# A change to a kernel

A Trainium2 kernel in raw Bass. Each change is traced through the code before it is run; then its result is given, and at the end why.

## The inputs

From the reference program:

~~~python
kernel_name = 'mk_flamingo_gated_d4_seqx_r8_1d4021'
~~~

The reference program's inputs, by name, type and shape:

~~~text
x: float32 [8, 256, 128]
ctx_1024: float32 [8, 256, 128]
mask_BxS2_if0: int32 [8, 256]
g_xattn: float32 [4]
g_ffn: float32 [4]
L0_ffn_ew: float32 [6, 3]
L0_ffn_act_w: float32 [6]
L0_ffn_We: float32 [20, 128, 128]
L0_ffn_be: float32 [20, 128]
L0_ffn_Wq: float32 [6, 128, 128]
L0_ffn_Wk: float32 [6, 128, 128]
L0_ffn_Wv: float32 [6, 128, 128]
L0_ffn_Wo: float32 [6, 128, 128]
L0_ffn_ln_g: float32 [128]
L0_ffn_ln_b: float32 [128]
L1_xattn_ln_gamma: float32 [128]
L1_xattn_ln_beta: float32 [128]
L1_xattn_w_q: float32 [128, 1024]
L1_xattn_w_kv: float32 [128, 2048]
L1_xattn_w_out: float32 [1024, 128]
L1_xattn_b_out: float32 [128]
L1_xattn_gate: float32 [1]
L1_ffn_clip_x: float32 [1]
L1_ffn_clip_down: float32 [1]
L1_ffn_w_gate: float32 [352, 128]
L1_ffn_w_up: float32 [352, 128]
L1_ffn_w_down: float32 [128, 352]
L2_xattn_W: float32 [128, 128]
L2_xattn_b: float32 [128]
L2_ffn_w1: float32 [512, 128]
L2_ffn_b1: float32 [512]
L2_ffn_w2: float32 [128, 512]
L2_ffn_b2: float32 [128]
L3_xattn_Wq: float32 [128, 128]
L3_xattn_bq: float32 [128]
L3_xattn_Wk: float32 [128, 128]
L3_xattn_bk: float32 [128]
L3_xattn_Wv: float32 [128, 128]
L3_xattn_bv: float32 [128]
L3_xattn_Wo: float32 [128, 128]
L3_xattn_bo: float32 [128]
L3_ffn_r1_w: float32 [64, 134]
L3_ffn_r1_b: float32 [64]
L3_ffn_r2_w: float32 [32, 64]
L3_ffn_w_up: float32 [32, 512, 128]
L3_ffn_w_down: float32 [32, 128, 256]
L3_ffn_a_up: float32 [16, 256, 128]
L3_ffn_a_down: float32 [16, 128, 128]
~~~

## The kernel

This version passes the check below. Parts that the changes do not touch are left out, as marked.

~~~python
from contextlib import ExitStack
import numpy as np
import concourse.bass as bass
from concourse import mybir
from concourse.alu_op_type import AluOpType as ALU
F32 = mybir.dt.float32
BF16 = mybir.dt.bfloat16
F32R = mybir.dt.float32r
U32 = mybir.dt.uint32
I32 = mybir.dt.int32
ACT = mybir.ActivationFunctionType
AX = mybir.AxisListType.X
RMAX = bass.bass_isa.ReduceOp.max
ds = bass.ds
P = 128
B, S, D = 8, 256, 128
NT = B * S // P
# ... lines 18 to 21 left out
class Heads:
# ... lines 23 to 25 left out
        self.halves = self.H // 8
# ... lines 27 to 30 left out
        self.top = self.pad + 1
        self.end = self.pad + 3
        self.scale = float(dh) ** -0.5
        self.pairs = self.H // 2
    def events(self):
        pairs, last = self.pairs, self.halves - 1
        out = [("K", 0, 0), ("K", 0, 1), ("T", 0, 0), ("T", 0, 1)]
        for s in range(B + 1):
            a, b, more = s < B, s >= 1, s + 1 < B
            for j in range(pairs):
                if j == pairs - 1 and more:
                    out += [("K", s + 1, 0), ("K", s + 1, 1)]
                if a:
                    out.append(("A", s, j))
                if j < pairs - 1 and b:
# ... lines 46 to 53 stand in the diff
                    out.append(("X", s - 1, 1))
                if a and j == pairs // 2:
                    out.append(("X", s, 0))
                if j == 1 and s >= 2:
                    out.append(("R", s - 2, last))
                if b and last and j == 5:
                    out.append(("R", s - 1, 0))
                if j == pairs - 2 and more:
                    out += [("T", s + 1, 0), ("T", s + 1, 1)]
        return out + [("R", B - 1, last)]
def flamingo(nc, T, out):
    with ExitStack() as ctx:
        def sb(name, shape, dt=F32, scope=ctx):
            return scope.enter_context(nc.sbuf_tensor(name, shape, dt))
        sems = {}
        def sem(name):
            if name not in sems:
                sems[name] = ctx.enter_context(nc.semaphore(name))
            return sems[name]
        banks = ctx.enter_context(nc.psum_tensor("bank", [P, 8, 512], F32))
        bank = [banks[:, i, :] for i in range(8)]
        bank16 = [b.bitcast(BF16) for b in bank]
        ident = sb("ident", [P, P])
        identb = sb("identb", [P, P], BF16)
# ... lines 78 to 80 left out
        ones = sb("ones", [P, P])
        gates = sb("gates", [P, 8])
        X = sb("X", [P, NT, D])
        Qf = sb("Qf", [P, NT, D])
        Kf = sb("Kf", [P, NT, D])
        V = sb("V", [P, NT * 16 * 32])
        OT = sb("OT", [P, 2, S])
        O = sb("O", [P, NT, D])
        Qst = sb("Qst", [P, 2, 2, 8, P], BF16)
        Kst = sb("Kst", [P, 2, 8, P], BF16)
# ... lines 91 to 98 stand in the diff
        st1 = sb("st1", [P, 256])
        st2 = sb("st2", [P, 256])
        st3 = sb("st3", [P, 256])
        stage_done = sem("stage_done")
        dma_in = sem("dma_in")
        dma_out = sem("dma_out")
        full = {"A": sem("full_act"), "D": sem("full_dve")}
        evac = {"A": sem("evac_act"), "D": sem("evac_dve")}
        ln_ask, ln_answer = sem("ln_ask"), sem("ln_answer")
        dve_chain, act_chain, pool_chain = sem("dve_chain"), sem("act_chain"), sem("pool_chain")
        q_split, k_split = sem("q_split"), sem("k_split")
        tpT_full, tpT_free = sem("tpT_full"), sem("tpT_free")
        tpK_full, tpK_free = sem("tpK_full"), sem("tpK_free")
        tpX_full, tpX_free = sem("tpX_full"), sem("tpX_free")
        sm_full, max_done, max_in = sem("sm_full"), sem("max_done"), sem("max_in")
        st_full, exp_done, pv_done, norm_done = sem("st_full"), sem("exp_done"), sem("pv_done"), sem("norm_done")
        ot_free, rt_full = sem("ot_free"), sem("rt_full")
        mean_ask, mean_full = sem("mean_ask"), sem("mean_full")
        class Seat:
# ... lines 118 to 124 left out
            def count(self, name, k=1):
                self.n[name] = self.n.get(name, 0) + k
                return self.n[name]
            def link(self, ins):
                self.links += 1
                ins.then_inc(self.chain, 1)
                self.eng.wait_ge(self.chain, self.links)
            def barrier(self):
                self.barriers += 1
                self.eng.drain().then_inc(stage_done, 1)
# ... lines 135 to 176 left out
        def bc(ap, shape):
            return ap.to_broadcast(shape)
# ... lines 179 to 193 left out
        def stack_fill(g, L, pad_bias=None):
# ... lines 195 to 202 left out
        def att_pool(g, L, base, pad=None, early=False):
# ... lines 204 to 207 left out
            for n in range(B):
                par = n % 2
                q = Qf[:, 2 * n:2 * n + 2, :].rearrange("p t (h d) -> p (t h) d", d=L.dh).unsqueeze(2)
                k = Kf[:, 2 * n:2 * n + 2, :].rearrange("p t (h d) -> p (t h) d", d=L.dh).unsqueeze(2)
                A = stack(Qst[:, par], L)[:, :, 0:L.pad].rearrange("p h (s d) -> p h s d", d=L.dh)
# ... lines 213 to 235 left out
        def att_steps(step):
            for s in range(-1, B):
                step(s, s % 2, s + 1 < B, s >= 0)
        def att_pe(p, L, base):
            pe = p.eng
            Nb, Pb, Ub = base["N"], base["P"], base["U"]
            Va = v_view(L)
# ... lines 243 to 246 left out
            def turning(kind, n, i):
                k = len(jobs)
                if k >= 3:
# ... lines 250 to 256 left out
                    else:
                        pe.wait_ge(norm_done, 2 * (Ub + L.halves * m + o + 1))
# ... lines 259 to 264 left out
            def mask_a(g):
                if g > 0:
                    pe.wait_ge(max_done, g)
                for t in range(2):
                    c = t * S + t * P
                    for x in range(2):
                        pe.matmul(bank[x][:, c:c + P], identb[:, :], cmask[:, 0, :], start=(t == 0), stop=False,
                                  skip_group_check=True)
            def mask_b(g):
                if g > 0:
                    pe.wait_ge(exp_done, g)
# ... lines 276 to 280 left out
            for e, (kind, n, i) in enumerate(events):
# ... lines 282 to 289 left out
                if kind == "A":
# ... lines 291 to 295 left out
                    for t in range(2):
                        w = P if (L.causal and t == 0) else S
                        for x in range(2):
                            rs, u = rows(2 * i + x, L.pad + 1)
# ... lines 300 to 303 left out
                elif kind == "B":
                    if i % (L.pairs // 2) == 0:
                        pe.wait_ge(tpX_free, 2 * (Nb + n) + i // (L.pairs // 2) + 1)
                    if not L.causal and g > 0:
                        pe.wait_ge(exp_done, g)
                    for t in range(2):
                        q0 = P if (L.causal and t == 1) else 0
                        for x in range(2):
                            rs, u = rows(2 * i + x, L.end)
                            last = pe.matmul(bank[2 + x][:, t * S:t * S + S - q0], KT[rs, n % 2, u, t * P:(t + 1) * P],
                                             QpT[rs, u, q0:S], start=(not L.causal and t == 0), stop=True,
# ... lines 315 to 333 stand in the diff
                    b = turning(kind, n, i)
                    pe.wait_ge(ot_free, u + 1)
                    for t in range(2):
                        for k in range(2):
                            last = pe.transpose(bank[b][:, (2 * t + k) * P:(2 * t + k + 1) * P],
                                                OT[:, k, t * P:(t + 1) * P], ident[:, :])
                    last.then_inc(rt_full, 1)
                elif kind == "T":
# ... lines 342 to 353 left out
            turns = [e for e in L.events() if e[0] in "TKXR"]
            return {e: 5 + k % 3 for k, e in enumerate(turns)}
        def att_act(a, L, base):
            act = a.eng
            Nb, Pb, Ub = base["N"], base["P"], base["U"]
            place = turn_bank(L)
            w = 3 * P if L.causal else 2 * S
# ... lines 361 to 373 stand in the diff
                    act.copy(QT[:, n % 2, :, i * P:(i + 1) * P],
                             bank16[place[kind, n, i]].rearrange("p (u q) -> p u q", u=8)).then_inc(tpT_free, 1)
                elif kind == "X":
                    act.wait_ge(tpX_full, 2 * (Nb + n) + i + 1)
                    act.copy(QpT[:, 4 * i:4 * i + 4, :],
                             bank16[place[kind, n, i]].rearrange("p (u q) -> p u q", u=4)).then_inc(tpX_free, 1)
        def att_dve(v, L, base):
            d = v.eng
            Nb, Pb, Ub = base["N"], base["P"], base["U"]
            place = turn_bank(L)
            for kind, n, i in L.events():
                if kind == "K":
                    d.wait_ge(tpK_full, 2 * (Nb + n) + i + 1)
                    d.tensor_copy(KT[:, n % 2, :, i * P:(i + 1) * P],
                                  bank16[place[kind, n, i]].rearrange("p (u q) -> p u q", u=8)).then_inc(tpK_free, 1)
                elif kind == "A":
# ... lines 390 to 392 left out
                    if L.causal:
                        d.tensor_reduce(Mx[:, 0, hs], banks[:, 0:2, 0:P], AX, ALU.max)
                        d.tensor_reduce(Mx[:, 1, hs], banks[:, 0:2, S:2 * S], AX, ALU.max).then_inc(max_done, 1)
                    else:
                        d.tensor_reduce(Mx[:, :, hs].rearrange("p t h -> p h t"),
                                        banks[:, 0:2, :].rearrange("p h (t k) -> p h t k", t=2),
                                        AX, ALU.max).then_inc(max_done, 1)
                    if (i + 1) % (L.pairs // 2) == 0:
# ... lines 401 to 406 left out
                        d.tensor_scalar(St[:, :, :, L.top:L.top + 1], m, -1.0, None, ALU.mult).then_inc(max_in, 1)
                        d.wait_ge(max_in, c + 1)
                        d.scalar_tensor_tensor(out=St[:, :, :, L.top + 1:L.end], in0=m, scalar=-1.0,
                                               in1=St[:, :, :, L.top:L.top + 1], op0=ALU.mult,
                                               op1=ALU.subtract).then_inc(max_in, 1)
                elif kind == "R":
# ... lines 413 to 418 left out
                    d.reciprocal(R, o[:, :, :, L.dh:L.dh + 1]).then_inc(norm_done, 1)
                    d.wait_ge(norm_done, 2 * u + 1)
                    y = O[:, 2 * n:2 * n + 2, 8 * L.dh * i:8 * L.dh * (i + 1)]
                    d.tensor_tensor(y.rearrange("p t (x d) -> p t x d", d=L.dh), o[:, :, :, 0:L.dh],
                                    bc(R, [P, 2, 8, L.dh]), ALU.mult).then_inc(norm_done, 1)
        attentions = [Heads(8, True)] + [Heads(16, False)] * 6 + [Heads(8, True), Heads(8, False)]
        bases, nb_, pb_, ub_ = [], 0, 0, 0
        for L in attentions:
            bases.append({"N": nb_, "P": pb_, "U": ub_})
            nb_, pb_, ub_ = nb_ + B, pb_ + B * L.pairs, ub_ + B * L.halves
# ... lines 429 to 453 left out
        def loaded(seat, n):
            seat.eng.wait_ge(dma_in, 16 * seat.count("in", n))
# ... lines 456 to 574 left out
                return seat.eng.copy(o, b) if me == "A" else seat.eng.tensor_copy(o, b)
# ... lines 576 to 583 left out
        def put_v(seat, me, L):
            def put(c, b):
                o = v_view(L)[:, 4 * c:4 * c + 4, :, 0:L.dh].rearrange("p t h d -> p (t h) d")
                i = b.rearrange("p (x d) -> p x d", d=L.dh)
                return seat.eng.copy(o, i) if me == "A" else seat.eng.tensor_copy(o, i)
            return put
        def flat(t):
            return t[:, :, :].rearrange("p t c -> p (t c)")
        s1 = ExitStack()
        nodes = sb("nodes", [P, 6, B * S], scope=s1)
# ... lines 594 to 600 stand in the diff
        actw = sb("actw", [P, 6], scope=s1)
        lng = sb("lng", [P, 2, D], scope=s1)
        s1.close()
        NODES, edge = [], 0
        for c in range(6):
            nsrc = min(c + 1, 5)
            src = c - nsrc
            NODES.append(((edge + nsrc - 1, c), (edge, src + 1), (edge + nsrc // 2, src + nsrc // 2 + 1)))
            edge += nsrc
        def row_bc(name, n):
            return T[name].rearrange("(a n) -> a n", a=1).to_broadcast([P, n])
        qk_ready = sem("qk_ready")
        def l0f_sp(s):
            e = s.eng
            for dst, src in ((We[:], T["L0_ffn_We"].rearrange("e i o -> i e o")),
# ... lines 616 to 624 left out
                e.dma_start(dst, src).then_inc(dma_in, 16)
# ... lines 626 to 662 left out
        def l0f_empty(seat, me, c, second):
            if not second:
# ... lines 665 to 669 left out
                seat.eng.drain().then_inc(qk_ready, 1)
# ... lines 671 to 694 left out
        def l0f_dve(v):
# ... lines 696 to 716 left out
            v.link(d.scalar_tensor_tensor(out=X[:], in0=Qf[:], scalar=gates[:, 4:5], in1=X[:],
                                          op0=ALU.mult, op1=ALU.add))
        def l0f_end(seat):
            seat.barrier()
        H1, DH1 = 16, 64
        s2 = ExitStack()
        xnT = sb("xnT", [P, B * S], scope=s2)
# ... lines 724 to 767 stand in the diff
                             (w_out[:], T["L1_xattn_w_out"].rearrange("(c p) o -> p c o", p=P)),
# ... lines 769 to 955 stand in the diff
                self.gated, self.fb, self.names, self.gate = gated, fb, names, gate
                self.F = 4 * fb
                self.nw = 2 if gated else 1
        QUANTS = [Quant(True, 88, ("L1_ffn_w_gate", "L1_ffn_w_up", "L1_ffn_w_down"), 5),
                  Quant(False, P, ("L2_ffn_w1", None, "L2_ffn_w2"), 6)]
        assert QUANTS[0].F == 352 and QUANTS[1].F == 512
# ... lines 962 to 985 left out
        all_ask, all_done = sem("all_ask"), sem("all_done")
        def ffn_sp(s, Q, lay):
            e = s.eng
            for dst, src in lay:
                e.dma_start(dst, src).then_inc(dma_in, 16)
# ... lines 991 to 1002 left out
        def ffn_pool(g, Q):
# ... lines 1004 to 1006 left out
            for k in range(2):
                g.eng.wait_ge(all_ask, g.count("all"))
# ... lines 1009 to 1027 left out
        def ffn_dve(v, Q):
            d = v.eng
            fb, F, nw = Q.fb, Q.F, Q.nw
            lo, hi = (-128.0, 127.0) if Q.gated else (0.0, 255.0)
            top = {"apply_absolute_value": Q.gated}
# ... lines 1033 to 1043 left out
            W = w1[0:fb, 0:nw].rearrange("p a k d -> p (a k) d")
# ... lines 1045 to 1114 left out
            cp = seat.eng.copy if me == "A" else seat.eng.tensor_copy
# ... lines 1116 to 1125 left out
        def ffn_pe(p, Q):
# ... lines 1127 to 1155 left out
            for i in range(1 if Q.gated else 2):
                last = pe.matmul(b[:, i * P:(i + 1) * P], ones[:, :], diag[:, i], start=True, stop=True,
                                 skip_group_check=True)
            if Q.gated:
                last = pe.matmul(b[:, P:2 * P], ones[:, :], diag[:, 0], start=True, stop=True,
                                 skip_group_check=True)
# ... lines 1162 to 1170 left out
        def ffn_act(a, Q):
# ... lines 1172 to 1181 left out
            for c in range(4):
                for k in range(4):
                    i = 4 * c + k
                    b = a.take("A", "A")
                    if Q.gated:
                        if i >= 2:
                            act.wait_ge(evac["D"], a.emptied["D"] - 1)
                        act.activation(gact[0:fb, i % 2, :], bank[b][0:fb, :], ACT.Silu,
                                       scale=sw1[0:fb, 0, k:k + 1]).then_inc(evac["A"], 1)
                        a.take("D", "A")
                    else:
                        act.activation(hT[:, k, c * 512:(c + 1) * 512], bank[b][:, :], ACT.Relu,
                                       scale=sw1[:, 0, k:k + 1], bias=b1c[:, k:k + 1]).then_inc(evac["A"], 1)
# ... lines 1195 to 1200 left out
        ctxT = sb("ctxT", [P, B * S], scope=s4)
# ... lines 1202 to 1259 left out
        ln_ready, v_blank = sem("ln_ready"), sem("v_blank")
        def x_dve(v, k):
# ... lines 1262 to 1265 left out
            if k == 3:
                d.drain().then_inc(ln_ready, 1)
# ... lines 1268 to 1290 left out
            def onto_x(c, b):
                x = X[:, 4 * c:4 * c + 4, :]
                return d.scalar_tensor_tensor(out=x, in0=b.rearrange("p (t c) -> p t c", t=4), scalar=g, in1=x,
                                              op0=ALU.mult, op1=ALU.add)
            empty(v, "D", onto_x, who="DDDD")
            v.barrier()
        E, G, CAP, HID = 32, 16, 80, 64
        assert CAP == int(1.25 * B * S / E)
        NTOK = B * S
        s5 = ExitStack()
# ... lines 1301 to 1307 stand in the diff
        iotaE = sb("iotaE", [P, E], scope=s5)
        iotaT = V[:, 0:NTOK]
        pr = sb("pr", [P, NT, E], scope=s5)
        hit = sb("hit", [P, 2, NT, E], scope=s5)
        t8 = sb("t8", [P, NT, 8], scope=s5)
        i8 = sb("i8", [P, NT, 8], U32, scope=s5)
        i2 = sb("i2", [P, 2, NT], scope=s5)
# ... lines 1315 to 1335 left out
        m_xt_full, m_xt_free = sem("m_xt_full"), sem("m_xt_free")
        m_up_full, m_sil, m_h = sem("m_up_full"), sem("m_sil"), sem("m_h")
        m_y_full, m_yb, m_sel, m_comb = sem("m_y_full"), sem("m_yb"), sem("m_sel"), sem("m_comb")
        m_w = [sem("m_w_even"), sem("m_w_odd")]
        m_g = [sem(f"m_gathered{i}") for i in range(4)]
        m_chain = sem("m_chain")
        xg_out = sem("xg_out")
# ... lines 1343 to 1347 left out
        def moe_sp(s):
            e = s.eng
            for dst, src in moe_loads():
                e.dma_start(dst, src).then_inc(dma_in, 16)
            s.count("in", 6)
            def load_group(g, par):
                for dst, src in ((Wup[:, par], T["L3_upT"][ds(g, 1)].rearrange("a p e j -> p (a e) j")),
# ... lines 1355 to 1358 left out
                    e.dma_start(dst, src).then_inc(m_w[par], 16)
# ... lines 1360 to 1386 left out
        def moe_pe(p):
# ... lines 1388 to 1426 left out
            def up(e, u, par):
# ... lines 1428 to 1432 left out
                for k in range(6):
                    w = (Wup[:, par, q, k * P:(k + 1) * P] if k < 2 else Aup[:, par, 0:P] if k == 2 else
                         Wup[:, par, q, (k - 1) * P:k * P] if k < 5 else Aup[:, par, P:2 * P])
                    last = pe.matmul(o[:, k * CAP:(k + 1) * CAP], w, xeT[:, q, :], start=True, stop=True,
                                     skip_group_check=True)
# ... lines 1438 to 1456 left out
            def step(e, u, par, first=False, left=4):
                down(e, u, par)
                if left > 1:
                    up(e + 1, (u + 1) % 4, ((u + 1) % 4) // 2)
                if left > 2:
                    turn(e + 2, (u + 2) % 4)
                combine(e, u, first, left == 1)
# ... lines 1464 to 1521 left out
        def moe_dve(v):
# ... lines 1523 to 1557 left out
                    d.tensor_copy(stT[0:7, c * 512:(c + 1) * 512], bank[b][0:7, :]).then_inc(evac["D"], 1)
# ... lines 1559 to 1565 left out
            d.tensor_tensor(pr[:], lg, bc(m.unsqueeze(2), she), ALU.subtract).then_inc(evac["D"], 1)
# ... lines 1567 to 1579 left out
            for k in range(2):
                last = d.tensor_tensor(hit[:, k], bc(iotaE[:].unsqueeze(1), she),
# ... lines 1582 to 1594 left out
                    d.tensor_copy(sc[:, 0, c * 512:(c + 1) * 512], bank[b][0:E, :]).then_inc(evac["D"], 1)
# ... lines 1596 to 1608 left out
            d.tensor_copy(sloti[:], slot[:, 1]).then_inc(evac["D"], 1)
# ... lines 1610 to 1639 left out
            def step(e, u, end=False):
                back(e, u)
                if not end:
                    front(e + 1, (u + 1) % 4)
                    choose(e + 1, (u + 1) % 4)
# ... lines 1645 to 1771 left out
    arrays, T = {}, {}
    for name, a in laid.items():
        arrays[f"in_{name}"] = a
        T[name] = nc.dram_tensor(f"in_{name}", a.shape, _mybir.dt.from_np(a.dtype), kind="ExternalInput").ap()
# ... lines 1776 to 1781 left out
~~~

## The check

Each version is built for the chip and then run in the instruction-level simulator with its race detector on. The run must end, and the outputs must be finite and agree with the reference within bounds. A version can fail by a data race, a semaphore race, a deadlock, NaN or inf, wrong values, a read of memory that it has not written, or a refusal by the build. The simulator fills memory that was never written with NaN and refuses most reads of bytes that still belong to an earlier tile.

## Change 1, to the kernel above

~~~diff
--- before.py
+++ after.py
@@ -46,8 +46,8 @@
                     out.append(("B", s - 1, j + 1))
                 elif j == pairs - 1 and a:
                     out.append(("B", s, 0))
-                if b:
-                    out.append(("V", s - 1, j))
+                if b and j % 2 == 1:
+                    out.append(("V", s - 1, j // 2))
                     if j % 4 == 3:
                         out.append(("O", s - 1, j // 4))
                 if b and j == 0:
@@ -91,8 +91,8 @@
         QT = sb("QT", [P, 2, 8, S], BF16)
         KT = sb("KT", [P, 2, 8, S], BF16)
         QpT = sb("QpT", [P, 8, S], BF16)
-        Pt = sb("Pt", [P, 4, 512])
-        Pp = Pt[:].rearrange("p (y i) c -> p y i c", y=2)
+        Pt = sb("Pt", [P, 8, 512])
+        Pp = Pt[:].rearrange("p (y i) c -> p y i c", y=4)
         Mx = sb("Mx", [P, 2, 16])
         Rden = sb("Rden", [P, 2, 16])
         rest = sb("rest", [P, 2 * S])
@@ -315,19 +315,18 @@
                                              skip_group_check=True)
                     last.then_inc(st_full, 1)
                 elif kind == "V":
-                    pe.wait_ge(exp_done, g + 1)
-                    u = Ub + L.halves * n + i // 4
-                    if i % 4 == 0 and u > 0:
+                    f = Pb + L.pairs * n + 2 * i
+                    pe.wait_ge(exp_done, f + 2)
+                    u = Ub + L.halves * n + i // 2
+                    if i % 2 == 0 and u > 0:
                         pe.wait_ge(ot_free, u)
+                    c = S * (i % 2)
                     for k in range(2):
                         q0 = P if (L.causal and k == 1) else 0
-                        for x in range(2):
-                            h = 2 * i + x
-                            r = slice(32 * (h % 4), 32 * (h % 4) + 32)
-                            c = S * (h % 8 // 4)
-                            last = pe.matmul(bank[4][r, c + q0:c + S], Va[:, 2 * n + k, h, :],
-                                             Pp[:, g % 2, x, k * S:k * S + S - q0], start=(k == 0), stop=(k == 1),
-                                             skip_group_check=True)
+                        for x in range(4):
+                            last = pe.matmul(bank[4][32 * x:32 * x + 32, c + q0:c + S], Va[:, 2 * n + k, 4 * i + x, :],
+                                             Pp[:, (f + x // 2) % 4, x % 2, k * S:k * S + S - q0], start=(k == 0),
+                                             stop=(k == 1), skip_group_check=True)
                     last.then_inc(pv_done, 1)
                 elif kind == "R":
                     u = Ub + L.halves * n + i
@@ -361,13 +360,13 @@
             for kind, n, i in L.events():
                 g = Pb + L.pairs * n + i
                 if kind == "O":
-                    act.wait_ge(pv_done, Pb + L.pairs * n + 4 * (i + 1))
+                    act.wait_ge(pv_done, (Pb + L.pairs * n) // 2 + 2 * (i + 1))
                     act.copy(OT[:].rearrange("p k q -> p (k q)"), bank[4]).then_inc(ot_free, 1)
                 elif kind == "B":
                     act.wait_ge(st_full, g + 1)
-                    if g >= 2:
-                        act.wait_ge(pv_done, g - 1)
-                    act.activation(Pp[:, g % 2, :, 0:w], banks[:, 2:4, 0:w], ACT.Exp,
+                    if g >= 4:
+                        act.wait_ge(pv_done, g // 2 - 1)
+                    act.activation(Pp[:, g % 4, :, 0:w], banks[:, 2:4, 0:w], ACT.Exp,
                                    scale=L.scale).then_inc(exp_done, 1)
                 elif kind == "T":
                     act.wait_ge(tpT_full, 2 * (Nb + n) + i + 1)
@@ -594,7 +593,7 @@
         qcol = sb("qcol", [P, B * S], scope=s1)
         tcol = sb("tcol", [P, B * S], scope=s1)
         We = sb("We", [P, 20, D], scope=s1)
-        Wn = sb("Wn", [P, 4, 6, D], scope=s1)
+        Wn = V[:, NT * 8 * 32:NT * 8 * 32 + 24 * D].rearrange("p (k c o) -> p k c o", k=4, c=6)
         beT = sb("beT", [P, 20], scope=s1)
         ew = sb("ew", [P, 18], scope=s1)
         ewbe = sb("ewbe", [P, 18], scope=s1)
@@ -724,44 +723,55 @@
         w_q = sb("w_q", [P, H1 * DH1], scope=s2)
         w_kv = sb("w_kv", [P, 2 * H1 * DH1], scope=s2)
         w_out = sb("w_out", [P, 8, D], scope=s2)
-        ctxb = sb("ctxb", [P, 2, S], scope=s2)
-        qk = sb("qk", [P, 2, 8, 2 * S], scope=s2)
-        qkb = sb("qkb", [P, 2, 2 * S], BF16, scope=s2)
-        Vb = V[:, :].rearrange("p (a k h e) -> p a k h e", a=2, k=2, h=H1)
-        AnT = sb("AnT", [P, 8, S], scope=s2)
-        Esel = sb("Esel", [32, H1, P], BF16, scope=s2)
-        NM = sb("NM", [P, 2, 2, H1], BF16, scope=s2)
-        NMT = sb("NMT", [32, S], BF16, scope=s2)
+        qk_hi = sb("qk_hi", [P, 2, 4, 2 * S], F32R, scope=s2)
+        qk_lo = sb("qk_lo", [P, 2, 4, 2 * S], F32R, scope=s2)
+        AnT = sb("AnT", [P, 2, 8, S], scope=s2)
+        outT = sb("outT", [P, S], scope=s2)
+        Esel = sb("Esel", [P, 8, P], BF16, scope=s2)
+        NM = sb("NM", [P, 2, P], BF16, scope=s2)
+        NMT = sb("NMT", [P, S], BF16, scope=s2)
         gb = sb("gb", [P, 2], scope=s2)
         brow = sb("brow", [P, D], scope=s2)
         g1 = sb("g1", [P, 1], scope=s2)
         s2.close()
-        assert nb_ == 9 * B
-        prep_full, prep_act, prep_dve = sem("prep_full"), sem("prep_act"), sem("prep_dve")
-        vch_full, vch_free, nm_full, nm_free = sem("vch_full"), sem("vch_free"), sem("nm_full"), sem("nm_free")
-        eo_full, eo_free = sem("eo_full"), sem("eo_free")
-        ctx_in = [sem("ctx_in_even"), sem("ctx_in_odd")]
-        nmax_in, pair_done = sem("nmax_in"), sem("pair_done")
+        ctxA = Kf[:].rearrange("p t c -> p (t c)")
+        Vr = V[:].rearrange("p (u k h d) -> p u k h d", u=8, k=2, h=8)
+        NMr = NM[:].rearrange("p t (r c) -> p t r c", r=2)
+        UNITS = 2 * B
+        p_full, hi_done, lo_done = sem("p_full"), sem("hi_done"), sem("lo_done")
+        vch_full, vch_free = sem("vch_full"), sem("vch_free")
+        nm_in, nm_full, nm_free = sem("nm_in"), sem("nm_full"), sem("nm_free")
         l1_sm, l1_max, l1_st, l1_exp, l1_pv = sem("l1_sm"), sem("l1_max"), sem("l1_st"), sem("l1_exp"), sem("l1_pv")
-        def order1(a, b):
-            out = [("N", 0)] if b else []
-            for j in range(8):
+        pair_done = sem("pair_done")
+        eo_full, eo_copy, et_full, eo_free = sem("eo_full"), sem("eo_copy"), sem("et_full"), sem("eo_free")
+        def order1():
+            out = [("V", 0, 0), ("V", 0, 1), ("V", 1, 0), ("V", 1, 1)]
+            for u in range(-1, UNITS):
+                a, b = u + 1 < UNITS, u >= 0
+                for j in range(4):
+                    if a:
+                        out.append(("P", u + 1, j))
+                        if j > 0:
+                            out.append(("A", u + 1, j - 1))
+                    if b:
+                        out.append(("B", u, j))
+                        if j > 0:
+                            out.append(("W", u, j - 1))
+                    if b and j >= 2:
+                        out.append(("G", u, j - 2))
+                    elif u >= 1 and j == 0:
+                        out.append(("G", u - 1, 3))
+                    if u >= 2 and u % 2 == 0 and j >= 2:
+                        out.append(("E" if j == 2 else "T", u // 2 - 1, 0))
                 if a:
-                    out.append(("P", j))
-                    if j % 2 == 0:
-                        out.append(("V", j // 2))
-                for i in range(2):
-                    if b:
-                        out.append(("B", 2 * j + i))
-                    if a and j > 0:
-                        out.append(("A", 2 * j - 2 + i))
-            if b:
-                out.append(("B", 16))
-            if a:
-                out += [("A", 14), ("A", 15), ("M", 0)]
-            if b:
-                out.append(("E", 0))
-            return out
+                    out.append(("A", u + 1, 3))
+                if b:
+                    out += [("W", u, 3), ("G", u, 2)]
+                if b and u + 2 < UNITS:
+                    out += [("V", u + 2, 0), ("V", u + 2, 1)]
+                if a:
+                    out.append(("N", u + 1, 0))
+            return out + [("G", UNITS - 1, 3), ("E", B - 1, 0), ("T", B - 1, 0)]
         def l1x_sp(s):
             e = s.eng
             for dst, src in ((w_q[:], T["L1_xattn_w_q"]), (w_kv[:], T["L1_xattn_w_kv"]),
@@ -769,187 +779,190 @@
                              (gb[:, 0:1], T["L1_xattn_ln_gamma"].rearrange("(p a) -> p a", a=1)),
                              (gb[:, 1:2], T["L1_xattn_ln_beta"].rearrange("(p a) -> p a", a=1)),
                              (brow[:], row_bc("L1_xattn_b_out", D)),
-                             (g1[:], row_bc("L1_xattn_gate", 1))):
+                             (g1[:], row_bc("L1_xattn_gate", 1)), (ctxA, T["ctxT"])):
                 e.dma_start(dst, src).then_inc(dma_in, 16)
-            s.count("in", 7)
+            s.count("in", 8)
             s.barrier()
-            for b in range(B):
-                if b >= 2:
-                    e.wait_ge(prep_full, 8 * (b - 1))
-                    e.wait_ge(vch_full, 4 * (b - 1))
-                e.dma_start(ctxb[:, b % 2], T["ctxT"][:, b * S:(b + 1) * S]).then_inc(ctx_in[b % 2], 16)
             s.barrier()
         def l1x_pool(g):
-            i32 = ident[0:32, 0:16].unsqueeze(2)
-            j32 = ident[0:32, 16:32].unsqueeze(2)
-            g.link(g.eng.tensor_tensor(Esel[:], bc(i32, [32, H1, P]), bc(j32, [32, H1, P]), ALU.add))
-            g.link(g.eng.memset(V[:, :], 1.0))
-            g.count("in", 7)
+            e = g.eng
+            def eye(c):
+                return bc(ident[:, c:c + 8].unsqueeze(2), [P, 8, P])
+            g.link(e.tensor_tensor(Esel[:], eye(0), eye(8), ALU.add))
+            g.link(e.tensor_tensor(Esel[:], Esel[:], eye(64), ALU.add))
+            g.link(e.tensor_tensor(Esel[:], Esel[:], eye(72), ALU.add))
+            g.link(e.memset(NM[:], 0.0))
+            g.count("in", 8)
             g.barrier()
             g.barrier()
         def l1x_pe(p):
             pe = p.eng
-            loaded(p, 7)
+            loaded(p, 8)
             p.barrier()
             transposes_pe(p, lambda t: Qf[:, t, :])
             p.settle()
-            def values(s, par, h):
-                j = h // 2
-                pe.wait_ge(l1_exp, H1 * s + h + 1)
-                if h % 2 == 0 and j >= 2:
-                    pe.wait_ge(pair_done, 4 * (8 * s + j - 1))
-                o = bank[4 if j % 2 == 0 else 7][:, S * (h % 2):S * (h % 2) + S]
-                for k in range(2):
-                    last = pe.matmul(o, Vb[:, par, k, h, :], Pt[:, h % 4, k * S:(k + 1) * S],
-                                     start=(k == 0), stop=(k == 1), skip_group_check=True)
-                last.then_inc(l1_pv, 1)
-            def step(s, par, a, b):
-                for kind, i in order1(a, b):
-                    if kind == "N":
-                        pe.wait_ge(nmax_in, 2 * (s + 1))
-                        for t in range(2):
-                            last = pe.transpose(bank16[6][0:32, t * P:(t + 1) * P],
-                                                NM[:, t].rearrange("p a h -> p (a h)"), identb[:, :])
-                        last.then_inc(nm_full, 1)
-                    elif kind == "P":
-                        if i == 0:
-                            pe.wait_ge(ctx_in[1 - par], 8 * s + (16 if par == 0 else 24))
-                            pe.wait_ge(eo_free, s + 1) if not isinstance(s, int) or s >= 0 else None
-                        else:
-                            pe.wait_ge(prep_act, 8 * (s + 1) + i)
-                            pe.wait_ge(prep_dve, 8 * (s + 1) + i)
-                        pe.matmul(bank[5][:, 0:S], w_q[:, i * P:(i + 1) * P], xnT[:, (s + 1) * S:(s + 2) * S],
-                                  start=True, stop=True, skip_group_check=True)
-                        pe.matmul(bank[5][:, S:2 * S], w_kv[:, i * P:(i + 1) * P], ctxb[:, 1 - par],
-                                  start=True, stop=True, skip_group_check=True).then_inc(prep_full, 1)
-                    elif kind == "V":
-                        if i == 0 and b:
-                            pe.wait_ge(nm_free, s + 1)
-                        if i > 0:
-                            pe.wait_ge(vch_free, 4 * (s + 1) + i)
-                        t, c = i // 2, i % 2
-                        pe.matmul(bank[6][:, :], ctxb[:, 1 - par, t * P:(t + 1) * P],
-                                  w_kv[:, H1 * DH1 + c * 512:H1 * DH1 + (c + 1) * 512],
-                                  start=True, stop=True).then_inc(vch_full, 1)
-                    elif kind == "A":
-                        if i % 2 == 0:
-                            pe.wait_ge(prep_dve, 8 * (s + 1) + i // 2 + 1)
-                        if i >= 2 or not isinstance(s, int) or s >= 0:
-                            pe.wait_ge(l1_max, H1 * (s + 1) + i - 1)
-                        r = slice(64 * (i % 2), 64 * (i % 2) + 64)
-                        x = qkb[r, (i // 2) % 2]
-                        for t in range(2):
-                            last = pe.matmul(bank[i % 2][:, t * S:(t + 1) * S], x[:, t * P:(t + 1) * P],
-                                             x[:, S:2 * S], start=True, stop=True, skip_group_check=True)
-                        last.then_inc(l1_sm, 1)
-                    elif kind == "B":
-                        h = i
-                        if h < H1:
-                            if h == 0:
-                                pe.wait_ge(nm_free, s + 1)
-                            if h >= 2:
-                                pe.wait_ge(l1_exp, H1 * s + h - 1)
-                            r = slice(64 * (h % 2), 64 * (h % 2) + 64)
-                            x = qk[r, par, h // 2]
-                            for t in range(2):
-                                o = bank[2 + h % 2][:, t * S:(t + 1) * S]
-                                pe.matmul(o, x[:, S + t * P:S + (t + 1) * P], x[:, 0:S], start=True, stop=False,
-                                          skip_group_check=True)
-                                last = pe.matmul(o, Esel[:, h, :], NMT[:, :], start=False, stop=True,
+            for kind, u, j in order1():
+                g = 4 * u + j
+                b, r = u // 2, u % 2
+                if kind == "P":
+                    if g > 0:
+                        pe.wait_ge(lo_done, g)
+                    w = slice(((4 * r) + j) * P, ((4 * r) + j + 1) * P)
+                    pe.matmul(bank[5][:, 0:S], w_q[:, w], xnT[:, b * S:(b + 1) * S],
+                              start=True, stop=True, skip_group_check=True)
+                    pe.matmul(bank[5][:, S:2 * S], w_kv[:, w], ctxA[:, b * S:(b + 1) * S],
+                              start=True, stop=True, skip_group_check=True).then_inc(p_full, 1)
+                elif kind == "V":
+                    if j == 1:
+                        pe.wait_ge(vch_free, 2 * u + 1)
+                    elif u == 1:
+                        pe.wait_ge(vch_free, 2)
+                    elif u >= 2:
+                        pe.wait_ge(nm_free, u - 1)
+                        if u >= 4 and u % 2 == 0:
+                            pe.wait_ge(eo_free, u // 2 - 1)
+                    c = H1 * DH1 + r * 512
+                    pe.matmul(bank[6], ctxA[:, b * S + j * P:b * S + (j + 1) * P], w_kv[:, c:c + 512],
+                              start=True, stop=True).then_inc(vch_full, 1)
+                elif kind == "A":
+                    pe.wait_ge(hi_done, g + 1)
+                    if g > 0:
+                        pe.wait_ge(l1_max, g)
+                    for t in range(2):
+                        for x in range(2):
+                            y = qk_hi[64 * x:64 * x + 64, r, j]
+                            last = pe.matmul(bank[x][:, t * S:(t + 1) * S], y[:, t * P:(t + 1) * P], y[:, S:2 * S],
+                                             start=(t == 0), stop=True, skip_group_check=True)
+                    last.then_inc(l1_sm, 1)
+                elif kind == "N":
+                    pe.wait_ge(nm_in, 3 * u + 3)
+                    pe.wait_ge(vch_free, 2 * min(u + 2, UNITS))
+                    if u == UNITS - 1:
+                        pe.wait_ge(eo_free, B - 1)
+                    for t in range(2):
+                        last = pe.transpose(bank16[6][:, t * P:(t + 1) * P], NM[:, t], identb[:, :])
+                    last.then_inc(nm_full, 1)
+                elif kind == "B":
+                    if j == 0:
+                        pe.wait_ge(nm_free, u + 1)
+                    pe.wait_ge(lo_done, g + 1)
+                    if g > 0:
+                        pe.wait_ge(l1_exp, g)
+                    for t in range(2):
+                        k = slice(S + t * P, S + (t + 1) * P)
+                        for f in range(4):
+                            for x in range(2):
+                                rs = slice(64 * x, 64 * x + 64)
+                                hi, lo = qk_hi[rs, r, j], qk_lo[rs, r, j]
+                                w, m = ((hi[:, k], hi[:, 0:S]), (hi[:, k], lo[:, 0:S]), (lo[:, k], hi[:, 0:S]),
+                                        (Esel[rs, 2 * j + x, :], NMT[rs, :]))[f]
+                                last = pe.matmul(bank[2 + x][:, t * S:(t + 1) * S], w, m, start=(t == 0 and f == 0),
+                                                 stop=(f == 3), skip_group_check=True)
+                    last.then_inc(l1_st, 1)
+                elif kind == "W":
+                    pe.wait_ge(l1_exp, g + 1)
+                    if j == 0:
+                        pe.wait_ge(vch_free, 2 * u + 2)
+                    if g >= 2:
+                        pe.wait_ge(pair_done, 2 * (g - 1))
+                    y = bank[4 + 3 * (j % 2)]
+                    for o in range(2):
+                        for k in range(2):
+                            for x in range(2):
+                                w = Vr[:, u % 8, k, 2 * j + x, :] if o == 0 else ones[:, 0:64]
+                                last = pe.matmul(y[64 * x:64 * x + 64, o * S:(o + 1) * S], w,
+                                                 Pp[:, g % 4, x, k * S:(k + 1) * S], start=(k == 0), stop=(k == 1),
                                                  skip_group_check=True)
-                            last.then_inc(l1_st, 1)
-                        if h >= 1:
-                            values(s, par, h - 1)
-                    elif kind == "E":
-                        pe.wait_ge(pair_done, 32 * (s + 1))
-                        if a:
-                            pe.wait_ge(prep_act, 8 * (s + 2))
-                        for t in range(2):
-                            for c in range(8):
-                                last = pe.matmul(bank[5][:, t * P:(t + 1) * P],
-                                                 AnT[:, c, t * P:(t + 1) * P], w_out[:, c, :],
-                                                 start=(c == 0), stop=(c == 7), skip_group_check=True)
-                        last.then_inc(eo_full, 1)
-            att_steps(step)
+                    last.then_inc(l1_pv, 1)
+                elif kind == "E":
+                    pe.wait_ge(pair_done, 16 * (u + 1))
+                    pe.wait_ge(nm_free, min(2 * u + 3, UNITS))
+                    for c in range(8):
+                        last = pe.matmul(bank[6][:, 0:S], w_out[:, c, :], AnT[:, u % 2, c, :], start=(c == 0),
+                                         stop=(c == 7), skip_group_check=True)
+                    last.then_inc(eo_full, 1)
+                elif kind == "T":
+                    pe.wait_ge(eo_copy, u + 1)
+                    for t in range(2):
+                        last = pe.transpose(bank[6][:, S + t * P:S + (t + 1) * P], outT[:, t * P:(t + 1) * P],
+                                            ident[:, :])
+                    last.then_inc(et_full, 1)
             p.barrier()
         def l1x_act(a):
             act = a.eng
             rstd_act(a, NT)
             rstd_act(a, NT)
-            loaded(a, 7)
+            loaded(a, 8)
             a.link(act.activation(g1[:], g1[:], ACT.Tanh))
             a.barrier()
             empty(a, "A", put_affine(a, "A", xnT, gb[:, 0:1], gb[:, 1:2]))
-            def step(s, par, na, nb):
-                for kind, i in order1(na, nb):
-                    if kind == "P":
-                        act.wait_ge(prep_full, 8 * (s + 1) + i + 1)
-                        act.copy(qk[:, 1 - par, i, :], bank[5][:, :]).then_inc(prep_act, 1)
-                    elif kind == "V":
-                        act.wait_ge(vch_full, 4 * (s + 1) + i + 1)
-                        t, c = i // 2, i % 2
-                        dst = Vb[:, 1 - par, t, 8 * c:8 * c + 8, :].rearrange("p h e -> p (h e)")
-                        act.copy(dst.rearrange("p (q z d) -> p q z d", z=4, d=DH1)[:, :, 0:4:3, :],
-                                 bank[6][:, :].rearrange("p (q z d) -> p q z d", z=2, d=DH1)).then_inc(vch_free, 1)
-                    elif kind == "B" and i < H1:
-                        act.wait_ge(l1_st, H1 * s + i + 1)
-                        if i >= 4:
-                            act.wait_ge(l1_pv, H1 * s + i - 3)
-                        act.activation(Pt[:, i % 4, :], bank[2 + i % 2][:, :], ACT.Exp,
-                                       scale=float(DH1) ** -0.5).then_inc(l1_exp, 1)
-            att_steps(step)
+            for kind, u, j in order1():
+                g = 4 * u + j
+                if kind == "P":
+                    act.wait_ge(p_full, g + 1)
+                    act.copy(qk_hi[:, u % 2, j, :], bank[5]).then_inc(hi_done, 1)
+                elif kind == "V":
+                    act.wait_ge(vch_full, 2 * u + j + 1)
+                    act.copy(Vr[:, u % 8, j].rearrange("p h d -> p (h d)"), bank[6]).then_inc(vch_free, 1)
+                elif kind == "B":
+                    act.wait_ge(l1_st, g + 1)
+                    if g >= 4:
+                        act.wait_ge(l1_pv, g - 3)
+                    act.activation(Pp[:, g % 4], banks[:, 2:4, :], ACT.Exp,
+                                   scale=float(DH1) ** -0.5).then_inc(l1_exp, 1)
+                elif kind == "E":
+                    act.wait_ge(eo_full, u + 1)
+                    act.copy(outT[:], bank[6][:, 0:S]).then_inc(eo_copy, 1)
             a.barrier()
         def l1x_dve(v):
             d = v.eng
             ln_dve(v, X[:], Qf[:], O[:], 1e-5)
             ln_dve(v, Qf[:], Qf[:], O[:], 1e-5)
-            loaded(v, 7)
+            loaded(v, 8)
             v.barrier()
             empty(v, "D", put_affine(v, "D", xnT, gb[:, 0:1], gb[:, 1:2]))
             v.link(d.tensor_tensor(g1[:], g1[:], gates[:, 1:2], ALU.mult))
             v.link(d.tensor_scalar(brow[:], brow[:], g1[:, 0:1], None, ALU.mult))
             v.link(d.tensor_tensor(X[:], X[:], bc(brow[:].unsqueeze(1), [P, NT, D]), ALU.add))
-            d.drain().then_inc(eo_free, 1)
-            def norm(s, j):
-                d.wait_ge(l1_pv, H1 * s + 2 * j + 2)
-                o = bank[4 if j % 2 == 0 else 7]
-                lo, hi = slice(0, 64), slice(64, P)
-                n0 = 4 * (8 * s + j)
-                if n0:
-                    d.wait_ge(pair_done, n0)
-                d.reciprocal(st1[lo, :], o[hi, 0:S]).then_inc(pair_done, 1)
-                d.reciprocal(st1[hi, :], o[lo, S:2 * S]).then_inc(pair_done, 1)
-                d.wait_ge(pair_done, n0 + 2)
-                d.tensor_tensor(AnT[lo, j, :], o[lo, 0:S], st1[lo, :], ALU.mult).then_inc(pair_done, 1)
-                d.tensor_tensor(AnT[hi, j, :], o[hi, S:2 * S], st1[hi, :], ALU.mult).then_inc(pair_done, 1)
-            def step(s, par, na, nb):
-                for kind, i in order1(na, nb):
-                    if kind == "N":
-                        d.wait_ge(nm_full, s + 1)
-                        d.tensor_copy(NMT[:, :], bank16[6][0:32, 0:S]).then_inc(nm_free, 1)
-                    elif kind == "P":
-                        d.wait_ge(prep_act, 8 * (s + 1) + i + 1)
-                        d.tensor_copy(qkb[:, i % 2, :], qk[:, 1 - par, i, :]).then_inc(prep_dve, 1)
-                    elif kind == "A":
-                        d.wait_ge(l1_sm, H1 * (s + 1) + i + 1)
-                        d.tensor_reduce(Mx[:, :, i], bank[i % 2][:, :].rearrange("p (t k) -> p t k", t=2),
-                                        AX, ALU.max).then_inc(l1_max, 1)
-                    elif kind == "M":
-                        d.wait_ge(l1_max, H1 * (s + 2))
-                        d.tensor_scalar(NM[:, :, 0, :], Mx[:, :, 0:H1], -1.0, None, ALU.mult).then_inc(nmax_in, 1)
-                        d.wait_ge(nmax_in, 2 * (s + 1) + 1)
-                        d.scalar_tensor_tensor(out=NM[:, :, 1, :], in0=Mx[:, :, 0:H1], scalar=-1.0,
-                                               in1=NM[:, :, 0, :], op0=ALU.mult,
-                                               op1=ALU.subtract).then_inc(nmax_in, 1)
-                    elif kind == "B" and i >= 2 and i % 2 == 0:
-                        norm(s, i // 2 - 1)
-                    elif kind == "E":
-                        d.wait_ge(eo_full, s + 1)
-                        d.scalar_tensor_tensor(out=X[:, 2 * s:2 * s + 2, :],
-                                               in0=bank[5][:, 0:S].rearrange("p (t c) -> p t c", t=2),
-                                               scalar=g1[:, 0:1], in1=X[:, 2 * s:2 * s + 2, :],
-                                               op0=ALU.mult, op1=ALU.add).then_inc(eo_free, 1)
-            att_steps(step)
+            for kind, u, j in order1():
+                g = 4 * u + j
+                b, r = u // 2, u % 2
+                m = Mx[:, :, 8 * r:8 * r + 8]
+                if kind == "P":
+                    d.wait_ge(hi_done, g + 1)
+                    d.tensor_tensor(qk_lo[:, r, j, :], bank[5], qk_hi[:, r, j, :].bitcast(F32),
+                                    ALU.subtract).then_inc(lo_done, 1)
+                elif kind == "A":
+                    d.wait_ge(l1_sm, g + 1)
+                    d.tensor_reduce(m[:, :, 2 * j:2 * j + 2].rearrange("p t h -> p h t"),
+                                    banks[:, 0:2, :].rearrange("p h (t k) -> p h t k", t=2),
+                                    AX, ALU.max).then_inc(l1_max, 1)
+                    if j == 3:
+                        d.wait_ge(l1_max, g + 1)
+                        if u > 0:
+                            d.wait_ge(nm_full, u)
+                        top = bc(m.unsqueeze(2), [P, 2, 2, 8])
+                        d.tensor_scalar(NMr[:, :, :, 0:8], top, -1.0, None, ALU.mult).then_inc(nm_in, 1)
+                        d.wait_ge(nm_in, 3 * u + 1)
+                        for x in range(2):
+                            d.scalar_tensor_tensor(out=NMr[:, :, x, 8:16], in0=m, scalar=-1.0, in1=NMr[:, :, x, 0:8],
+                                                   op0=ALU.mult, op1=ALU.subtract).then_inc(nm_in, 1)
+                elif kind == "N":
+                    d.wait_ge(nm_full, u + 1)
+                    d.tensor_copy(NMT[:], bank16[6][:, 0:S]).then_inc(nm_free, 1)
+                elif kind == "G":
+                    d.wait_ge(l1_pv, g + 1)
+                    if g > 0:
+                        d.wait_ge(pair_done, 2 * g)
+                    y = bank[4 + 3 * (j % 2)]
+                    d.reciprocal(st1[:], y[:, S:2 * S]).then_inc(pair_done, 1)
+                    d.wait_ge(pair_done, 2 * g + 1)
+                    d.tensor_tensor(AnT[:, b % 2, 4 * r + j, :], y[:, 0:S], st1[:], ALU.mult).then_inc(pair_done, 1)
+                elif kind == "T":
+                    d.wait_ge(et_full, u + 1)
+                    x = X[:, 2 * u:2 * u + 2, :]
+                    d.scalar_tensor_tensor(out=x, in0=bank[6][:, S:2 * S].rearrange("p (t c) -> p t c", t=2),
+                                           scalar=g1[:, 0:1], in1=x, op0=ALU.mult, op1=ALU.add).then_inc(eo_free, 1)
             v.barrier()
         class Quant:
             def __init__(self, gated, fb, names, gate):
@@ -1301,7 +1314,7 @@
         st = sb("st", [P, NT, 8], scope=s5)
         stT = sb("stT", [8, NTOK], scope=s5)
         xfT = sb("xfT", [P, NTOK], scope=s5)
-        hr = sb("hr", [HID, NTOK], scope=s5)
+        hr = Pt[0:HID, 0:4, :].rearrange("p i c -> p (i c)")
         r1 = sb("r1", [P, HID], scope=s5)
         r1s = sb("r1s", [8, HID], scope=s5)
         r2 = sb("r2", [HID, E], scope=s5)
~~~

### Trace

1. Inventory, in diff order.
   - `events`: V is now emitted on odd j with index `j // 2`.
   - `Pt` goes from 4 to 8 rows of 512, and `Pp` from 2 to 4 slots.
   - PE "V" handles four heads, touching `exp_done`, `ot_free`, `pv_done` and bank 4.
   - ACT "O" and "B" get new `pv_done` thresholds.
   - `Wn` becomes columns 4096 to 7168 of `V`.
   - L1 cross-attention is rewritten: `qk_hi`/`qk_lo` (F32R), `AnT`, `outT`, `Esel`, `NM`, `NMT`, `ctxA` in `Kf`, `Vr` in `V`, banks 0 to 7 and new semaphores.
   - `hr` moves into `Pt`.

2. Shared attention, indices. The old head was h = 2i+x, at rows 32(h%4) and column S(h%8//4). The new head is 4i+x, so the rows are 32x and the column is S(i%2). The probabilities of head 4i+x belong to pair 2i+x//2, half x%2, which is `Pp[:, (f + x // 2) % 4, x % 2, ...]`. These agree. With k outer, each 32-partition quadrant gets its start matmul, then its accumulate. The second column half is opened only after the first half's group has ended, so cleared bits do no harm.

3. Do the new counts match? V(i) waits `exp_done >= f+2`, which covers both pairs. Exp g reuses the slot of g-4. That pair is read by global V number (g-4)//2, so the count needed is g//2-1, as written. Trips: g=4 waits 1, g=5 waits 1, g=6 waits 2. O(i) waits pairs·n/2 + 2(i+1) beyond Pb/2; pairs is 4 or 8, so the division is exact. `u = Ub + halves*n + i // 2` on even i is the old condition.

4. Could the later V starve exp? At j=3 the list gives B(4), then V(1). Exp 4 needs only V(0), issued at j=1. At j = pairs-1, B(s,0) needs the V of four pairs back, also issued. No cycle. O at j=3 and j=7 still lies under an odd j and follows its V.

5. `Wn` in `V`: NT·8·32 = 4096 and 24·128 = 3072, ending at 7168 of 8192, so in bounds. By the gate numbers and sections the next stage is L1 cross-attention, where all of `Vr` is rewritten. The 32-wide ones columns were already spoiled by the old L1 stage. The later blanking sits in left-out lines under `v_blank`, and so does the load of `Wn`. The printed lines show no conflict.

6. `ctxA`: the DMA fills `Kf` before the first barrier. `ln_dve` uses X, Qf and O, and the transposes read Qf. `loaded(..., 8)` matches seven loads plus one, and SP and Pool also count 8. SP, Pool, PE, ACT and DVE each keep two barriers.

7. Space: L1 locals drop about 48.6 KiB and add about 52 KiB, and `Pt` adds 8 KiB. The total cannot be formed, because declarations are left out. The printed persistent buffers plus this scope come to roughly 200 KiB, so some risk remains.

8. `Esel` and `NM`: `Esel[p,h,:]` is 1 for p in {h, 8+h, 64+h, 72+h}. `NMr` puts the rounded negative maximum at 64x+h and the residual at 64x+8+h. Slice `rs` with head 2j+x selects exactly those two rows. Unused columns are zero through the Pool memset, so no NaN is multiplied. The Pool writes are linked, then fenced by the barrier.

9. Bank 5: P(g) waits `lo_done >= g`. ACT copies first (`hi_done`), then DVE waits `hi_done` and subtracts, so the two readers never overlap. PSUM supplies only one DVE input. The refill of `qk_*` for u+2 follows B(u) on PE through `p_full`; the Trainium skill's TensorE page states that matmuls complete in program order.

10. Banks 0 to 3: A starts at t=0 only; t=1 finds cleared bits and overwrites. B starts at t=0,f=0; t=1,f=0 overwrites and the rest accumulate. The Trainium skill's PSUM page gives this rule. Row tiles x=0 and x=1 go to separate banks. A waits `l1_max >= g` and B waits `l1_exp >= g`. The product hi·hi + hi·lo + lo·hi leaves only the small lo·lo term, and A needs only an approximate maximum since the same maximum shifts numerator and denominator.

11. Bank 6, start. V(0,1) waits `vch_free` 1, V(1,0) waits 2, V(1,1) waits 3. N(0) waits `nm_in` 3 and `vch_free` 4. At u=0, V(2,0) waits `nm_free` 1, given by N(0); then N(1) waits `vch_free` 6.

12. Bank 6, middle. At u=2: E(0) waits `nm_free` 3 (N(2) came at the end of u=1) and `pair_done` 16 (unit 1's G(3) was at j=0). T(0) waits `eo_copy` 1. V(4,0) waits `nm_free` 3 and `eo_free` 1. N(3) waits `vch_free` 10, which is V through unit 4. All increments come from earlier events.

13. Bank 6, end. At u=14 no V follows T(6), so would N(15) collide with DVE's read? It waits `eo_free >= B-1` = 7, which T(6) gives. The final E(7) waits `nm_free` min(17,16)=16 and `pair_done` 128, which is 64 G events times 2.

14. Banks 4 and 7: W(g) waits `pair_done >= 2(g-1)`, the end of G(g-2) on that bank. W(u,1) needs G(u-1,3), listed at j=0. Column tiles at 0 and 64 share K=128, and o=1 starts after o=0 is complete. G writes st1, waits 2g+1, then multiplies. `Vr` slot u%8 is refilled eight units later, after W by PE order. `Pp` slot g%4 waits `l1_pv >= g-3`.

15. `AnT[b%2]`: G of batch b+2 follows `l1_pv` of a W issued after E(b). `NM` rewriting waits `nm_full >= u`, and the residual ops wait `3u+1`; PE waits 3u+3. `NMT` is rewritten after `nm_full` of N(u+1), which follows B(u). `outT` transposes land as [query, channel] for `X[:, 2u+t]`.

16. Operands: F32R outputs are written as F32R by ACT and DVE, and both sides of each matmul have one dtype. The Trainium skill does not say more about K=64 float32r tiles. `hr` is 64×2048 within `Pt`, whose attention use is over by then as far as the printed stages show.

17. Weighing: no ordering or value fault was found. The riskiest access is bank 6 shared by V, N, E and T. It is closed at the tail by `pe.wait_ge(eo_free, B - 1)` and elsewhere by `pe.wait_ge(eo_free, u // 2 - 1)`. The residual risks are SBUF space and the unseen `V` blanking. The forecast is that the check will pass.

Verdict before the run: it passes the check (chance of passing: 80 in 100).

### Result

The version passed the check. It also gave the right result on a Trainium2 chip.

## Why change 1 passed

A near version failed with a data race:

~~~text
PsumBankConflict: PSUM bank conflict (core 0): DVE READ(bank) and the earlier PE WRITE(bank) both use PSUM bank 7, partitions 0-31, and nothing orders them: the earlier instruction is PE instruction #7163 and engine DVE is only synchronized with PE instructions through #7142.
Prior Instruction I-15871 :  PE Matmult out=[dt.float32@bank_set+3840:[[4096, 64], [1, 256]]] in=[dt.float32@Pt_set+1024:[[4096, 128], [1, 256]], dt.float32@ones_set:[[128, 128], [1, 64]]] start_tensor_calc=True stop_tensor_calc=False tile_size=(128, 64) tile_position=(0, 0) 
[cut]
~~~

From that version to this one:

~~~diff
--- before.py
+++ after.py
@@ -866,10 +866,10 @@
                     if g >= 2:
                         pe.wait_ge(pair_done, 2 * (g - 1))
-                    c = slice(S * (j % 2), S * (j % 2) + S)
+                    y = bank[4 + 3 * (j % 2)]
                     for o in range(2):
                         for k in range(2):
                             for x in range(2):
                                 w = Vr[:, u % 8, k, 2 * j + x, :] if o == 0 else ones[:, 0:64]
-                                last = pe.matmul(bank[4 if o == 0 else 7][64 * x:64 * x + 64, c], w,
+                                last = pe.matmul(y[64 * x:64 * x + 64, o * S:(o + 1) * S], w,
                                                  Pp[:, g % 4, x, k * S:(k + 1) * S], start=(k == 0), stop=(k == 1),
                                                  skip_group_check=True)
@@ -955,8 +955,8 @@
                     if g > 0:
                         d.wait_ge(pair_done, 2 * g)
-                    c = slice(S * (j % 2), S * (j % 2) + S)
-                    d.reciprocal(st1[:], bank[7][:, c]).then_inc(pair_done, 1)
+                    y = bank[4 + 3 * (j % 2)]
+                    d.reciprocal(st1[:], y[:, S:2 * S]).then_inc(pair_done, 1)
                     d.wait_ge(pair_done, 2 * g + 1)
-                    d.tensor_tensor(AnT[:, b % 2, 4 * r + j, :], bank[4][:, c], st1[:], ALU.mult).then_inc(pair_done, 1)
+                    d.tensor_tensor(AnT[:, b % 2, 4 * r + j, :], y[:, 0:S], st1[:], ALU.mult).then_inc(pair_done, 1)
                 elif kind == "T":
                     d.wait_ge(et_full, u + 1)
~~~

The easiest place to break is the pair of PSUM banks that W fills and G empties. PE may issue W(g) once `pe.wait_ge(pair_done, 2 * (g - 1))` passes, which means G(g-2) is done while G(g-1) may still be reading. `y = bank[4 + 3 * (j % 2)]` keeps this safe: g = 4u + j has the parity of j, so W(g) and G(g-1) use different banks, and G(g-2), the last reader of W(g)'s bank, has been waited for.

The near version kept the same waits but put values in bank 4 and sums in bank 7, alternating only the column half `c`. The PE write named in the message starts at bank element 3840 = 7·512 + 256, the upper half of bank 7. Its `Pt_set+1024` is slot 1, so g is odd. The DVE read is likely the reciprocal of G(g-1) on the lower half: G(g-1) waits only for W(g-1), so nothing orders it against W(g).

The rule is in the Trainium skill's PSUM page: two engines must not access one bank and quadrant together, even at disjoint columns, and PSUM is to be guarded by bank and quadrant. The message reports the same conflict. This version also gave the right result on a chip; the near version has no chip run shown.

The trace in hindsight. Step 14 decided it: the wait reaches "the end of G(g-2) on that bank", and the bank follows the parity of j. It did not spell out that G(g-1) may still run, on the other bank.

Step 17 is false where it says bank 6 is closed "elsewhere by `pe.wait_ge(eo_free, u // 2 - 1)`". That wait covers only V with j = 0 and even u ≥ 4. Other reuses rest on `nm_free`, `vch_free` and `eo_copy`, as steps 11 to 13 had traced.

Steps 5, 7 and 16 rested partly on left-out lines: the load of `Wn`, the blanking of `V`, the space total, and the use of `Pt` by `hr`. The pass settles these doubts, and that of the K=64 float32r matmuls.

To carry over. When a two-deep PSUM hand-off between TensorE and VectorE lets the writer run while the previous result is still being read, check that the two results alternate by bank, since alternating columns inside one bank and quadrant still conflicts.
